# A change to a kernel

A Trainium2 kernel in raw Bass. Each change is traced through the code before it is run; then its result is given, and at the end why.

## The inputs

From the reference program:

~~~python
kernel_name = 'mk_conv_preact_d1_conv_nhwc768_28fe0a'
_drawn_inputs = setup_inputs
def setup_inputs(seed: int = 0):
    np.random.seed(seed)
    _w = jnp.asarray
    def _rec_inputs():
        import jax
        import jax.numpy as jnp
        _gk = jax.random.key(seed)
        x = -4.65e-05 + 0.9999 * jax.random.normal(jax.random.fold_in(_gk, 1), (16, 64, 64, 768), jnp.float32)
        return x
    x = _rec_inputs()
    def _L0_conv_setup():
        import jax, jax.numpy as jnp
        import numpy as np
        B, H, W, D, R, E, K = (16, 64, 64, 768, 16, 4, 3)
        def conv2d(x, w, b):
            y = jax.lax.conv_general_dilated(x, w, window_strides=(1, 1), padding='SAME', dimension_numbers=('NCHW', 'OIHW', 'NCHW'))
            return y + b[None, :, None, None]
        key = jax.random.key(seed)
        ks = jax.random.split(key, 6)
        return {'x': jax.random.normal(ks[0], (B, H, W, D), jnp.float32), 'conv1_w': jax.random.normal(ks[1], (R, D, 1, 1), jnp.float32) * 0.02, 'conv1_b': jnp.zeros((R,), jnp.float32), 'convl_w': jax.random.normal(ks[2], (R, R, K, K), jnp.float32) * 0.05, 'convl_b': jnp.zeros((R,), jnp.float32), 'conv2_w': jax.random.normal(ks[3], (D, R, 1, 1), jnp.float32) * 0.05, 'conv2_b': jnp.zeros((D,), jnp.float32), 'H_w': jax.random.normal(ks[4], (E, R), jnp.float32) * 0.1, 'H_b': jnp.zeros((E,), jnp.float32)}
    _L0_conv_all = _L0_conv_setup()
    _L0_conv_in = {k: v for k, v in _L0_conv_all.items() if k in ('conv1_w', 'conv1_b', 'convl_w', 'convl_b', 'conv2_w', 'conv2_b', 'H_w', 'H_b', )}
    del _L0_conv_all
    return {
        "x": x,
        "L0_conv_conv1_w": _L0_conv_in["conv1_w"],
        "L0_conv_conv1_b": _L0_conv_in["conv1_b"],
        "L0_conv_convl_w": _L0_conv_in["convl_w"],
        "L0_conv_convl_b": _L0_conv_in["convl_b"],
        "L0_conv_conv2_w": _L0_conv_in["conv2_w"],
        "L0_conv_conv2_b": _L0_conv_in["conv2_b"],
        "L0_conv_H_w": _L0_conv_in["H_w"],
        "L0_conv_H_b": _L0_conv_in["H_b"],
    }
def setup_inputs(seed=0):
    import zlib
    import numpy as np
    out = dict(_drawn_inputs(seed))
    spreads = {'L0_conv_conv1_b': (0.0, 0.372),
     'L0_conv_convl_b': (0.0, 0.283),
     'L0_conv_conv2_b': (0.0, 0.1),
     'L0_conv_H_b': (0.0, 0.8)}
    factors = {'L0_conv_H_w': 8.0}
    for name, (base, spread) in spreads.items():
        noise = np.random.default_rng([zlib.crc32(name.encode()), seed]).standard_normal(out[name].shape)
        drawn = base * np.exp(spread * noise) if base else spread * noise
        out[name] = jnp.asarray(drawn.astype(out[name].dtype))
    for name, factor in factors.items():
        out[name] = (out[name] * factor).astype(out[name].dtype)
    return out
~~~

## The kernel

This version passes the check below. Parts that the changes do not touch are left out, as marked.

~~~python
from contextlib import ExitStack
import concourse.bass as bass
from concourse import mybir
F32 = mybir.dt.float32
F32R = mybir.dt.float32r
ALU = mybir.AluOpType
ACT = mybir.ActivationFunctionType
AX = mybir.AxisListType
P = 128
B, HH, WW, D = 16, 64, 64, 768
R, E = 16, 4
G = 32
CG = D // G
KB = D // P
NH = P // R
NB = HH // NH
PIX = NB * WW
QN = 4
TILES = HH * WW // P
SPS = TILES // QN
CHUNKS = SPS // 2
SLOTS = 12
LOW = 8
# ... lines 24 to 31 stand in the diff
UP, HERE, DOWN, FROM_ABOVE, FROM_BELOW, TOP, BOTTOM = range(7)
MAT_ROW_TAP = [LEFT, MID, RIGHT, LEFT, RIGHT, LEFT_EDGE, RIGHT_EDGE]
SAME, ABOVE, BELOW, FIRST, LAST = range(5)
MAT_MASK = [SAME, SAME, SAME, ABOVE, BELOW, FIRST, LAST]
def resize_taps():
    coef = []
    for e in range(E):
# ... lines 39 to 41 left out
        for d in (-1, 0, 1):
            inner = {-1: 0.0, 0: 0.0, 1: 0.0}
            first = last = 0.0
            for k in sampled:
                at = (k + d + 0.5) / f - 0.5
# ... lines 47 to 61 left out
def column_ranges(ax):
    return {LEFT: (slice(1, WW), slice(0, WW - 1)), MID: (slice(0, WW), slice(0, WW)),
            RIGHT: (slice(0, WW - 1), slice(1, WW)), LEFT_EDGE: (slice(0, 1), slice(0, 1)),
            RIGHT_EDGE: (slice(WW - 1, WW), slice(WW - 1, WW))}[ax]
def blk_ranges(m):
    return {UP: (slice(1, NB), slice(0, NB - 1)), HERE: (slice(0, NB), slice(0, NB)),
# ... lines 68 to 74 stand in the diff
    out_v = out.rearrange(slots_of, q=QN, p=2, j=4, bb=2)
    coef = resize_taps()
    ctx = ExitStack()
    scratch = ExitStack()
    with ctx:
        def sb(name, shape, dt=F32, stack=ctx):
            return stack.enter_context(nc.sbuf_tensor(name, shape, dt))
        def sem(name):
            return ctx.enter_context(nc.semaphore(name))
# ... lines 84 to 95 stand in the diff
        w1T = sb("w1T", [P, KB, R], stack=scratch)
# ... lines 97 to 123 stand in the diff
        all_one = sb("all_one", [P, P], F32R)
        w2_raw = sb("w2_raw", [P, KB, R])
        row_kind = sb("row_kind", [P, 4])
        w2_rep = sb("w2_rep", [P, KB, P])
# ... lines 128 to 134 stand in the diff
        add_ps = flat_ps[:, 0:2, 0:D]
        spread_ps = flat_ps[:, 2, :].rearrange("p (n c) -> p n c", n=2)
        img_v = img_ps[:, :].rearrange("p (k w) -> p k w", w=WW)
# ... lines 138 to 152 stand in the diff
        projected = sem("projected")
        moments_summed = sem("moments_summed")
        variance_ready = sem("variance_ready")
        deviation_ready = sem("deviation_ready")
        w1_ready = sem("w1_ready")
        xc_copied = sem("xc_copied")
        vector_step = sem("vector_step")
        pool_step = sem("pool_step")
        logits_done = sem("logits_done")
        logits_max = sem("logits_max")
# ... lines 163 to 175 stand in the diff
        lo_ready = sem("lo_ready")
        spread_done = sem("spread_done")
        es4_ready = sem("es4_ready")
        expanded = sem("expanded")
        added = sem("added")
        stored = [sem(f"stored{n}") for n in range(LOW)]
        block = ctx.enter_context(nc.Block())
        @block.sync
        def _(sp):
            def load(sample, i, n):
                p, j = slot_place(i)
                sp.dma_start(slot(n), x_v[sample, p, j]).then_inc(loaded[n], 16)
            def load_sample(loop, turn, first):
                for i in range(SPS):
                    at = SPS * turn + i
                    if not (first and at < SLOTS):
                        if i % 2 == 0:
# ... lines 193 to 199 stand in the diff
            with sp.Fori(1, LOOPS) as loop:
                for turn in range(TURNS):
                    load_sample(loop, turn, False)
            load_sample(LOOPS, 0, False)
            def store(order, sample, i):
                p, j = slot_place(i)
                sp.wait_ge(added, order * TILES + (i + 1) * QN)
                sp.dma_start(out_v[sample, p, j], slot(i)).then_inc(stored[i], 16)
            def reload(order, sample, i):
                sp.wait_ge(stored[i], order * 16 + 16)
# ... lines 210 to 222 left out
            for i in range(SPS):
                sp.wait_ge(stored[i], 16 * B)
        @block.gpsimd
        def _(pool):
            done = [0]
            def link(ins):
# ... lines 229 to 299 stand in the diff
                            xT_ps[:, buf, q, half * P:(half + 1) * P],
                            slot((SPS * turn + 2 * c + half) % SLOTS)[:, q, k * P:(k + 1) * P], ident[:, :])
                last.then_inc(transposed, 1)
            def project_step(loop, turn, step):
                c, k = divmod(step, KB)
                n = turn * STEPS + step
                pe.wait_ge(xT_copied, loop * (TURNS * STEPS) + n + 1)
                for q in range(QN):
                    last = nc.tensor.matmul(
                        img_ps[32 * q:32 * q + 32, 2 * P * (c // 2):2 * P * (c // 2 + 1)],
                        w1[:, k, c % 2, :], xT[:, n % XT, q, :],
# ... lines 311 to 321 stand in the diff
                pe.wait_ge(w1_ready, loop * TURNS + turn + 1)
                for step in range(STEPS):
                    ahead = step + LEAD
                    if ahead < STEPS:
                        transpose_step(loop, turn, ahead)
                    elif more:
                        if turn + 1 < TURNS:
                            transpose_step(loop, turn + 1, ahead - STEPS)
                        else:
                            transpose_step(loop + 1, 0, ahead - STEPS)
                    project_step(loop, turn, step)
            for step in range(LEAD):
                transpose_step(0, 0, step)
            project_sample(0, 0, True)
            project_sample(0, 1, True)
            project_sample(0, 2, True)
            with pe.Fori(1, LOOPS) as loop:
# ... lines 339 to 355 stand in the diff
                        img_v[:, blk_out, col_out], band[:, m, ax].rearrange("p h r -> p (h r)"),
                        xc_v[:, order, blk_in, col_in],
                        start=((m, ax) == CONV[0]), stop=((m, ax) == CONV[-1]))
                return last
            def spread_sample(order):
                pe.wait_ge(hi_ready, order + 1)
                pe.wait_ge(lo_ready, order + 1)
                for q in range(QN):
                    if q >= 2:
                        pe.wait_ge(es4_ready, order * QN + q - 1)
# ... lines 366 to 368 left out
            def expand_slot(order, i):
                p, j = slot_place(i)
                for q in range(QN):
                    n = i * QN + q
                    if i == 0:
                        pe.wait_ge(es4_ready, order * QN + q + 1)
                    if not (isinstance(order, int) and order == 0 and n < 2):
                        pe.wait_ge(added, order * TILES + n - 1)
                    for part in (slice(0, 512), slice(512, D)):
                        nc.tensor.matmul(add_ps[:, n % 2, part], all_one[:, :], b2[:, part], start=True, stop=False)
                        last = nc.tensor.matmul(add_ps[:, n % 2, part], es4[:, q, j * P:(j + 1) * P], w2[:, p, part],
                                                start=False, stop=True)
                    last.then_inc(expanded, 1)
            def expand_sample(order, following):
# ... lines 383 to 397 stand in the diff
                spread_sample(order)
                expand_sample(order, order + 1)
            spread_sample(B - 1)
# ... lines 401 to 413 stand in the diff
                act.wait_ge(projected, loop * (TURNS * STEPS) + (turn + 1) * STEPS)
                if isinstance(loop, int) and loop == LOOPS:
                    sample, at = B - 1, 0
                else:
                    sample, at = loop * TURNS + turn, loop * TURNS + turn + 1
                nc.scalar.activation(xc[:, at, :], img_ps[:, :], ACT.Identity, bias=bias_1[:, 1:2],
                                     accum_out=pooled[:, bass.ds(sample, 1)] if not isinstance(sample, int)
                                     else pooled[:, sample:sample + 1]).then_inc(xc_copied, 1)
            for turn in range(TURNS):
                project_sample(0, turn)
            with act.Fori(1, LOOPS) as loop:
                for turn in range(TURNS):
                    project_sample(loop, turn)
            project_sample(LOOPS, 0)
            act.wait_ge(logits_max, 1)
            nc.scalar.activation(gate[:, 3, :], gate[:, 0, :], ACT.Exp, bias=gate[:, 2, 0:1]).then_inc(logits_exp, 1)
            def split_sample(order):
                act.wait_ge(conv_done, order + 1)
                nc.scalar.activation(es_hi[:, :], img_ps[:, :], ACT.Identity,
                                     bias=bias_es[:, bass.ds(order, 1)]).then_inc(hi_ready, 1)
                for q in range(QN):
                    act.wait_ge(spread_done, order * QN + q + 1)
                    nc.scalar.copy(es4[:, q, :], spread_ps[:, q % 2, :]).then_inc(es4_ready, 1)
# ... lines 437 to 440 left out
        def _(dve):
            done = [0]
            base = [0]
            def link(ins):
                done[0] += 1
                ins.then_inc(vector_step, 1)
                dve.wait_ge(vector_step, base[0] + done[0])
            dve.wait_ge(consts_ready, 1)
# ... lines 449 to 455 stand in the diff
                    for a in range(NT):
                        fresh = True
                        for d in range(3):
                            c = coef[e][d][a]
                            if c == 0.0:
                                continue
                            if fresh:
                                link(nc.vector.tensor_scalar(rows_of[:, a], wl[:, d], c, None, ALU.mult))
                            else:
                                link(nc.vector.scalar_tensor_tensor(rows_of[:, a], wl[:, d], c, rows_of[:, a],
                                                                    ALU.mult, ALU.add))
                            fresh = False
                        if fresh:
                            link(nc.vector.memset(rows_of[:, a], 0.0))
                    for a in range(NT):
                        fresh = True
                        into = experts[:, e, :, a, :]
                        for d in range(3):
                            c = coef[e][d][a]
                            if c == 0.0:
                                continue
                            if fresh:
                                link(nc.vector.tensor_scalar(into, rows_of[:, :, d, :], c, None, ALU.mult))
                            else:
                                link(nc.vector.scalar_tensor_tensor(into, rows_of[:, :, d, :], c, into,
                                                                    ALU.mult, ALU.add))
# ... lines 482 to 508 stand in the diff
                                             AX.X, ALU.add))
                link(nc.vector.tensor_tensor(tmp, mean, mean, ALU.mult))
                link(nc.vector.tensor_tensor(var, mean_sq, tmp, ALU.subtract))
                nc.vector.tensor_scalar(var, var, 0.0, GN_EPS, ALU.max, ALU.add).then_inc(variance_ready, 1)
                dve.wait_ge(deviation_ready, loop * TURNS + turn + 1)
                link(nc.vector.reciprocal(inv, dev))
                link(nc.vector.tensor_tensor(tmp, inv, inv, ALU.mult))
                link(nc.vector.tensor_tensor(tmp, tmp, var, ALU.mult))
# ... lines 517 to 524 stand in the diff
                                                    accum_out=sums[:, 0:1]))
                link(nc.vector.tensor_tensor(bias_1[:, 1:2], bias_1[:, 0:1], sums[:, 0:1], ALU.subtract))
                for p in range(2):
                    ins = nc.vector.tensor_tensor(w1[:, :, p, p * R:(p + 1) * R], w1T[:, :, :],
                                                  of_channel[:, :].unsqueeze(2).broadcast_to([P, KB, R]), ALU.mult)
                ins.then_inc(w1_ready, 1)
            for turn in range(TURNS):
# ... lines 532 to 538 stand in the diff
                    take_stats(loop, turn)
                    fold_norm(loop, turn)
            assert done[0] - start == LINKS, done[0] - start
# ... lines 542 to 547 stand in the diff
            link(nc.vector.tensor_reduce(neg_max, logits, AX.X, ALU.max, negate=True))
            nc.vector.memset(rank, 0.0).then_inc(logits_max, 1)
            for j in range(E):
                dve.wait_ge(logits_max, 1)
# ... lines 552 to 561 left out
            nc.vector.tensor_tensor(gate_diag[:, :, :], gate_of.unsqueeze(1).broadcast_to([B, B, E]),
                                    ident[0:B, 0:B].unsqueeze(2).broadcast_to([B, B, E]), ALU.mult).then_inc(gate_rows, 1)
            dve.wait_ge(gates_spread, 1)
            table = misc_ps[:, 64:64 + B * E].rearrange("p (e b) -> p b e", e=E)
            whole = float(P * CHUNKS * 2)
            nc.vector.tensor_scalar(gates[:, 0, :], table[:, B - 1, :], whole, None, ALU.mult)
            link(nc.vector.tensor_scalar(gates[:, 1:B, :], table[:, 0:B - 1, :], whole, None, ALU.mult))
# ... lines 569 to 620 stand in the diff
                    uses = -(-(B * SPS - i) // SLOTS)
                    dve.wait_ge(loaded[i], (order + uses) * 16)
                    for q in range(QN):
                        n = i * QN + q
# ... lines 625 to 638 stand in the diff
def kernel(**inputs):
    import numpy as np
    import concourse.bacc as bacc
# ... lines 642 to 653 left out
~~~

## The check

Each version is built for the chip and then run in the instruction-level simulator with its race detector on. The run must end, and the outputs must be finite and agree with the reference within bounds. A version can fail by a data race, a semaphore race, a deadlock, NaN or inf, wrong values, a read of memory that it has not written, or a refusal by the build. The simulator fills memory that was never written with NaN and refuses most reads of bytes that still belong to an earlier tile.

## Change 1, to the kernel above

~~~diff
--- before.py
+++ after.py
@@ -24,8 +24,12 @@
 TURNS = 3
 LOOPS = (B - 1) // TURNS
 STEPS = CHUNKS * KB
-XT = 3
-LEAD = 3
+XT_PS = 3
+XT = 6
+LEAD = KB
+BATCHES = [(0, 2), (2, 1), (3, 1)]
+MOMENT_OPS = 2
+FOLD_OPS = 13
 GN_EPS = 1e-5
 LEFT, MID, RIGHT, LEFT_EDGE, RIGHT_EDGE = range(5)
 NT = 5
@@ -68,7 +72,8 @@
             DOWN: (slice(0, NB - 1), slice(1, NB)), FROM_ABOVE: (slice(0, 1), slice(NB - 1, NB)),
             FROM_BELOW: (slice(NB - 1, NB), slice(0, 1)), TOP: (slice(0, 1), slice(0, 1)),
             BOTTOM: (slice(NB - 1, NB), slice(NB - 1, NB))}[m]
-CONV = [(HERE, MID)] + [(m, a) for m in range(7) for a in range(NT) if (m, a) != (HERE, MID)]
+MAT_ORDER = [HERE, UP, DOWN, FROM_ABOVE, FROM_BELOW, TOP, BOTTOM]
+CONV = [(m, a) for m in MAT_ORDER for a in (MID, LEFT, RIGHT, LEFT_EDGE, RIGHT_EDGE)]
 def program(nc, x, conv1_w, conv1_b, convl_w, convl_b, conv2_w, conv2_b, H_w, H_b, out):
     slots_of = "b (q p j bb) w c -> b p j (bb w) q c"
     x_v = x.rearrange(slots_of, q=QN, p=2, j=4, bb=2)
@@ -84,12 +89,7 @@
         x_low = sb("x_low", [P, LOW, QN, D])
         xc = sb("xc", [P, B, PIX])
         ident = sb("ident", [P, P])
-        masks = sb("masks", [P, 5, NH, R])
-        experts = sb("experts", [P, E, NT, NT, R])
         pooled = sb("pooled", [P, B])
-        gates = sb("gates", [P, B, E])
-        bias_l = sb("bias_l", [P, 1])
-        bias_es = sb("bias_es", [P, B])
         small = sb("small", [P, 2, G])
         x_high = sb("x_high", [P, SLOTS - LOW, QN, D], stack=scratch)
         xT = sb("xT", [P, XT, QN, 2 * P], stack=scratch)
@@ -97,27 +97,27 @@
         w1 = sb("w1", [P, KB, 2, 2 * R], stack=scratch)
         group_sum = sb("group_sum", [P, G], stack=scratch)
         group_of = sb("group_of", [P, KB, G], stack=scratch)
-        stats = sb("stats", [P, CHUNKS, G, 6], stack=scratch)
-        moments = sb("moments", [P, CHUNKS, 2, G, 2], stack=scratch)
+        stats = sb("stats", [P, G, 6], stack=scratch)
+        moments = sb("moments", [P, len(BATCHES), 2, G, 2], stack=scratch)
         ones = sb("ones", [P, P], stack=scratch)
         norm = sb("norm", [P, 6, G], stack=scratch)
-        picked = sb("picked", [P, KB, G], stack=scratch)
         of_channel = sb("of_channel", [P, KB], stack=scratch)
         bias_1 = sb("bias_1", [P, 2], stack=scratch)
         sums = sb("sums", [P, 2], stack=scratch)
-        gate_w = sb("gate_w", [P, E], stack=scratch)
-        gate_b = sb("gate_b", [R, E], stack=scratch)
-        w1_rep, other = (x_high[:, SLOTS - LOW - 1, i, :] for i in range(2))
-        wl_raw = other[:, 0:R * 9].rearrange("p (o k) -> p o k", k=9)
-        rows_of = other[:, R * 9:R * 9 + NT * 3 * R].rearrange("p (a d o) -> p a d o", a=NT, d=3)
-        gate = x_high[0:B, 0, 0, 0:8 * E].rearrange("b (i e) -> b i e", i=8)
-        gate_diag = x_high[0:B, 0, 1, 0:B * E].rearrange("b (s e) -> b s e", s=B)
+        picked = stats[:, :, :].rearrange("p g t -> p (g t)").rearrange("p (k g) -> p k g", k=KB)
+        w1_rep = x_high[:, SLOTS - LOW - 1, 0, :]
+        gate = xT[0:B, 0, 0, 0:8 * E].rearrange("b (i e) -> b i e", i=8)
+        gate_diag = xT[0:B, 1, 0, 0:B * E].rearrange("b (s e) -> b s e", s=B)
         scratch.close()
-        taps = sb("taps", [P, NT, NT, R])
-        band = sb("band", [P, 7, NT, NH, R])
-        es_hi = sb("es_hi", [P, PIX], F32R)
-        es_lo = sb("es_lo", [P, PIX], F32R)
-        es4 = sb("es4", [P, QN, PIX], F32R)
+        masks = sb("masks", [P, 5, NH, R])
+        experts = sb("experts", [P, E, NT, NT, R])
+        gates = sb("gates", [P, B, E])
+        bias_l = sb("bias_l", [P, 1])
+        bias_es = sb("bias_es", [P, B])
+        gate_w = sb("gate_w", [P, E])
+        gate_b = sb("gate_b", [R, E])
+        wl_raw = sb("wl_raw", [P, R, 9])
+        rows_of = sb("rows_of", [P, NT, 3, R])
         spread = sb("spread", [P, QN, 2, P], F32R)
         w2 = sb("w2", [P, 2, D], F32R)
         b2 = sb("b2", [P, D], F32R)
@@ -128,7 +128,12 @@
         w2_hi = sb("w2_hi", [P, D], F32R)
         w2_lo = sb("w2_lo", [P, D])
         b2_raw = sb("b2_raw", [P, D])
-        xT_ps = ctx.enter_context(nc.psum_tensor("xT_ps", [P, XT, QN, 2 * P], F32))
+        taps = sb("taps", [P, NT, NT, R])
+        es_hi = sb("es_hi", [P, PIX], F32R)
+        es_lo = sb("es_lo", [P, PIX], F32R)
+        band = sb("band", [P, 7, NT, NH, R])
+        es4 = sb("es4", [P, QN, PIX], F32R)
+        xT_ps = ctx.enter_context(nc.psum_tensor("xT_ps", [P, XT_PS, QN, 2 * P], F32))
         img_ps = ctx.enter_context(nc.psum_tensor("img_ps", [P, PIX], F32))
         misc_ps = ctx.enter_context(nc.psum_tensor("misc_ps", [P, 512], F32))
         flat_ps = xT_ps[:, :, :, :].rearrange("p n q c -> p n (q c)")
@@ -138,15 +143,14 @@
         xc_v = xc[:, :, :].rearrange("p b (k w) -> p b k w", w=WW)
         def slot(n):
             return x_low[:, n] if n < LOW else x_high[:, n - LOW]
-        def chunk(n):
-            half = x_low[:, n:n + 2] if n < LOW else x_high[:, n - LOW:n - LOW + 2]
-            return half.rearrange("p s q c -> p (s q) c")
+        def tiles_of(n, count):
+            part = x_low[:, n:n + count] if n < LOW else x_high[:, n - LOW:n - LOW + count]
+            return part.rearrange("p s q c -> p (s q) c")
         loaded = [sem(f"loaded{n}") for n in range(SLOTS)]
         weights_in = sem("weights_in")
         consts_ready = sem("consts_ready")
-        weights_ready = sem("weights_ready")
+        w1_laid_out = sem("w1_laid_out")
         w1_in_psum = sem("w1_in_psum")
-        raw_used = sem("raw_used")
         stats_taken = sem("stats_taken")
         transposed = sem("transposed")
         xT_copied = sem("xT_copied")
@@ -163,13 +167,15 @@
         logits_exp = sem("logits_exp")
         gates_spread = sem("gates_spread")
         gate_rows = sem("gate_rows")
+        masks_ready = sem("masks_ready")
+        bias_zero = sem("bias_zero")
+        late_weights_in = sem("late_weights_in")
         gates_ready = sem("gates_ready")
         w2_in = sem("w2_in")
         w2_replicated = sem("w2_replicated")
         w2_transposed = sem("w2_transposed")
         w2_ready = sem("w2_ready")
         high_free = sem("high_free")
-        taps_ready = sem("taps_ready")
         band_ready = sem("band_ready")
         conv_done = sem("conv_done")
         hi_ready = sem("hi_ready")
@@ -193,7 +199,7 @@
                             last = (at - SLOTS) // 2 + 1
                             sp.wait_ge(transposed, loop * (TURNS * STEPS) + last * KB)
                     if first and at == SLOTS - 1:
-                        sp.wait_ge(raw_used, 1)
+                        sp.wait_ge(w1_laid_out, 1)
                     load(loop * TURNS + turn, i, at % SLOTS)
             for turn in range(TURNS):
                 load_sample(0, turn, True)
@@ -229,71 +235,44 @@
                 done[0] += 1
                 ins.then_inc(pool_step, 1)
                 pool.wait_ge(pool_step, done[0])
-            wl_v = convl_w.rearrange("o i y x -> i o (y x)")
-            w1_v = conv1_w.rearrange("r c y x -> r (c y x)")
-            for h in range(NH):
-                rows = slice(R * h, R * h + R)
-                pool.dma_start(w1_rep[rows, :], w1_v).then_inc(weights_in, 16)
-                pool.dma_start(wl_raw[rows, :, :], wl_v).then_inc(weights_in, 16)
-                pool.dma_start(bias_l[rows, :], convl_b.unsqueeze(1)).then_inc(weights_in, 16)
-                pool.dma_start(bias_1[rows, 0:1], conv1_b.unsqueeze(1)).then_inc(weights_in, 16)
-                pool.dma_start(gate_w[rows, :], H_w.rearrange("e r -> r e"),
-                               allow_slow_non_contiguous=True).then_inc(weights_in, 16)
-            pool.dma_start(gate_b[:, :], H_b.partition_broadcast(R)).then_inc(weights_in, 16)
+            def keep_where(tile, base, pattern, per_partition):
+                link(nc.gpsimd.affine_select(out=tile, in_=tile, compare_op=ALU.is_ge, fill=0.0, base=base,
+                                             pattern=pattern, channel_multiplier=per_partition))
             link(nc.gpsimd.memset(ident[:, :], 0.0))
             link(nc.gpsimd.affine_select(out=ident[:, :], in_=ident[:, :], compare_op=ALU.not_equal, fill=1.0,
                                          base=0, pattern=[[-1, P]], channel_multiplier=1))
             link(nc.gpsimd.memset(group_of[:, :, :], 1.0))
-            link(nc.gpsimd.affine_select(out=group_of[:, :, :], in_=group_of[:, :, :], compare_op=ALU.is_ge, fill=0.0,
-                                         base=0, pattern=[[P, KB], [-CG, G]], channel_multiplier=1))
-            link(nc.gpsimd.affine_select(out=group_of[:, :, :], in_=group_of[:, :, :], compare_op=ALU.is_ge, fill=0.0,
-                                         base=CG - 1, pattern=[[-P, KB], [CG, G]], channel_multiplier=-1))
-            link(nc.gpsimd.memset(masks[:, :, :, :], 1.0))
-            for kind, shift in ((SAME, 0), (ABOVE, -1), (BELOW, 1), (FIRST, 0), (LAST, 0)):
-                m = masks[:, kind]
-                link(nc.gpsimd.affine_select(out=m, in_=m, compare_op=ALU.is_ge, fill=0.0, base=-R * shift,
-                                             pattern=[[-R, NH], [0, R]], channel_multiplier=1))
-                link(nc.gpsimd.affine_select(out=m, in_=m, compare_op=ALU.is_ge, fill=0.0, base=R * shift + R - 1,
-                                             pattern=[[R, NH], [0, R]], channel_multiplier=-1))
-            link(nc.gpsimd.memset(masks[:, FIRST, 1:NH], 0.0))
-            link(nc.gpsimd.memset(masks[:, LAST, 0:NH - 1], 0.0))
+            keep_where(group_of[:, :, :], 0, [[P, KB], [-CG, G]], 1)
+            keep_where(group_of[:, :, :], CG - 1, [[-P, KB], [CG, G]], -1)
             link(nc.gpsimd.memset(ones[:, :], 1.0 / (P * CHUNKS * 2)))
             nc.gpsimd.memset(w1[:, :, :, :], 0.0).then_inc(consts_ready, 1)
             pool.wait_ge(high_free, 1)
-            pool.dma_start(w2_raw[:, :, :], conv2_w.rearrange("(k c) r y x -> c k (r y x)", k=KB)).then_inc(w2_in, 16)
             link(nc.gpsimd.memset(b2_raw[:, :], 0.0))
-            for row in (0, 32):
-                pool.dma_start(b2_raw[row:row + 1, :], conv2_b.unsqueeze(0)).then_inc(w2_in, 16)
-            def bands(order):
-                pool.wait_ge(taps_ready, order + 1)
-                for m in range(7):
-                    full = [P, NT, NH, R]
-                    ins = nc.gpsimd.tensor_tensor(
-                        out=band[:, m], in0=taps[:, MAT_ROW_TAP[m]].unsqueeze(2).broadcast_to(full),
-                        in1=masks[:, MAT_MASK[m]].unsqueeze(1).broadcast_to(full), op=ALU.mult)
-                ins.then_inc(band_ready, 1)
-            bands(0)
-            with pool.Fori(0, B - 1) as order:
-                pool.wait_ge(conv_done, order + 1)
-                bands(order + 1)
+            nc.gpsimd.memset(masks[:, LAST, 0:1], 0.0).then_inc(bias_zero, 1)
+            link(nc.gpsimd.memset(masks[:, :, :, :], 1.0))
+            for kind, shift in ((SAME, 0), (ABOVE, -1), (BELOW, 1), (FIRST, 0), (LAST, 0)):
+                keep_where(masks[:, kind], -R * shift, [[-R, NH], [0, R]], 1)
+                keep_where(masks[:, kind], R * shift + R - 1, [[R, NH], [0, R]], -1)
+            link(nc.gpsimd.memset(masks[:, FIRST, 1:NH], 0.0))
+            nc.gpsimd.memset(masks[:, LAST, 0:NH - 1], 0.0).then_inc(masks_ready, 1)
         @block.tensor
         def _(pe):
             pe.wait_ge(consts_ready, 1)
-            pe.wait_ge(weights_in, (5 * NH + 1) * 16)
+            pe.wait_ge(weights_in, 2 * NH * 16)
             for k in range(KB):
                 last = nc.tensor.transpose(flat_ps[:, 0, k * P:(k + 1) * P], w1_rep[:, k * P:(k + 1) * P], ident[:, :])
             last.then_inc(w1_in_psum, 1)
-            pe.wait_ge(weights_ready, 1)
+            pe.wait_ge(w1_laid_out, 1)
             def transpose_step(loop, turn, step):
                 c, k = divmod(step, KB)
                 n = turn * STEPS + step
-                buf = n % XT
+                buf = n % XT_PS
                 if k == 0:
                     for s in (2 * c, 2 * c + 1):
                         at = SPS * turn + s
                         pe.wait_ge(loaded[at % SLOTS], loop * 32 + (at // SLOTS + 1) * 16)
-                if not (isinstance(loop, int) and loop == 0 and n < XT):
-                    pe.wait_ge(xT_copied, loop * (TURNS * STEPS) + n - XT + 1)
+                if not (isinstance(loop, int) and loop == 0 and n < XT_PS):
+                    pe.wait_ge(xT_copied, loop * (TURNS * STEPS) + n - XT_PS + 1)
                 for q in range(QN):
                     for half in range(2):
                         last = nc.tensor.transpose(
@@ -311,11 +290,12 @@
                         start=(c % 2 == 0 and k == 0), stop=(c % 2 == 1 and k == KB - 1))
                 last.then_inc(projected, 1)
             def sum_moments(loop, turn):
-                for c in range(CHUNKS):
-                    pe.wait_ge(stats_taken, loop * (TURNS * CHUNKS) + turn * CHUNKS + c + 1)
+                count = len(BATCHES)
+                for i in range(count):
+                    pe.wait_ge(stats_taken, loop * (TURNS * count) + turn * count + i + 1)
                     last = nc.tensor.matmul(misc_ps[:, 0:4 * G], ones[:, :],
-                                            moments[:, c].rearrange("p m g t -> p (m g t)"),
-                                            start=(c == 0), stop=(c == CHUNKS - 1))
+                                            moments[:, i].rearrange("p m g t -> p (m g t)"),
+                                            start=(i == 0), stop=(i == count - 1))
                 last.then_inc(moments_summed, 1)
             def project_sample(loop, turn, more):
                 sum_moments(loop, turn)
@@ -339,17 +319,19 @@
                 for turn in range(TURNS):
                     project_sample(loop, turn, True)
             project_sample(LOOPS, 0, False)
+            pe.wait_ge(w2_replicated, 1)
             pe.wait_ge(xc_copied, B)
+            for k in range(KB):
+                last = nc.tensor.transpose(flat_ps[:, 0, k * P:(k + 1) * P], w2_rep[:, k, :], ident[:, :])
+            last.then_inc(w2_transposed, 1)
             nc.tensor.matmul(misc_ps[0:B, 0:E], pooled[:, :], gate_w[:, :], start=True, stop=True).then_inc(logits_done, 1)
             pe.wait_ge(gate_rows, 1)
             nc.tensor.matmul(misc_ps[:, 64:64 + B * E], ones[0:B, :], gate_diag[:, :, :].rearrange("p b e -> p (b e)"),
                              start=True, stop=True).then_inc(gates_spread, 1)
-            pe.wait_ge(w2_replicated, 1)
-            for k in range(KB):
-                last = nc.tensor.transpose(flat_ps[:, 0, k * P:(k + 1) * P], w2_rep[:, k, :], ident[:, :])
-            last.then_inc(w2_transposed, 1)
             def conv_part(order, part):
                 for m, ax in part:
+                    if ax == MID:
+                        pe.wait_ge(band_ready, order * 7 + MAT_ORDER.index(m) + 1)
                     blk_out, blk_in = blk_ranges(m)
                     col_out, col_in = column_ranges(ax)
                     last = nc.tensor.matmul(
@@ -383,15 +365,12 @@
                 for i in range(SPS):
                     expand_slot(order, i)
                     if following is not None and 3 <= i < 7:
-                        if i == 3:
-                            pe.wait_ge(band_ready, order + 2)
                         share = -(-len(CONV) // 4)
                         last = conv_part(following, CONV[(i - 3) * share:(i - 2) * share])
                         if i == 6:
                             last.then_inc(conv_done, 1)
+            conv_part(0, CONV).then_inc(conv_done, 1)
             pe.wait_ge(w2_ready, 1)
-            pe.wait_ge(band_ready, 1)
-            conv_part(0, CONV).then_inc(conv_done, 1)
             spread_sample(0)
             expand_sample(0, 1)
             with pe.Fori(1, B - 1) as order:
@@ -401,13 +380,34 @@
             expand_sample(B - 1, None)
         @block.scalar
         def _(act):
+            w1_v = conv1_w.rearrange("r c y x -> r (c y x)")
+            for h in range(NH):
+                rows = slice(R * h, R * h + R)
+                act.dma_start(w1_rep[rows, :], w1_v).then_inc(weights_in, 16)
+                act.dma_start(bias_1[rows, 0:1], conv1_b.unsqueeze(1)).then_inc(weights_in, 16)
+            def late_weights():
+                act.wait_ge(bias_zero, 1)
+                for row in (0, 32):
+                    act.dma_start(b2_raw[row:row + 1, :], conv2_b.unsqueeze(0)).then_inc(late_weights_in, 16)
+                act.dma_start(w2_raw[:, :, :], conv2_w.rearrange("(k c) r y x -> c k (r y x)", k=KB)
+                              ).then_inc(late_weights_in, 16)
+                act.dma_start(gate_b[:, :], H_b.partition_broadcast(R)).then_inc(late_weights_in, 16)
+                for h in range(NH):
+                    rows = slice(R * h, R * h + R)
+                    act.dma_start(wl_raw[rows, :, :], convl_w.rearrange("o i y x -> i o (y x)")
+                                  ).then_inc(late_weights_in, 16)
+                    act.dma_start(bias_l[rows, :], convl_b.unsqueeze(1)).then_inc(late_weights_in, 16)
+                    act.dma_start(gate_w[rows, :], H_w.rearrange("e r -> r e"),
+                                  allow_slow_non_contiguous=True).then_inc(late_weights_in, 16)
             def project_sample(loop, turn):
                 for step in range(STEPS):
                     n = turn * STEPS + step
                     act.wait_ge(transposed, loop * (TURNS * STEPS) + n + 1)
+                    if isinstance(loop, int) and loop == LOOPS and step == LEAD:
+                        late_weights()
                     if not (isinstance(loop, int) and loop == 0 and n < XT):
                         act.wait_ge(projected, loop * (TURNS * STEPS) + n - XT + 1)
-                    nc.scalar.copy(xT[:, n % XT], xT_ps[:, n % XT]).then_inc(xT_copied, 1)
+                    nc.scalar.copy(xT[:, n % XT], xT_ps[:, n % XT_PS]).then_inc(xT_copied, 1)
                     if step == LEAD - 1:
                         act.wait_ge(variance_ready, loop * TURNS + turn + 1)
                         nc.scalar.activation(norm[:, 1, :], norm[:, 0, :], ACT.Sqrt).then_inc(deviation_ready, 1)
@@ -449,7 +449,7 @@
             dve.wait_ge(w1_in_psum, 1)
             nc.vector.tensor_copy(w1T[:, :, :], flat_ps[:, 0, 0:D].rearrange("p (k m) -> p k m", k=KB)[:, :, 0:R])
             link(nc.vector.tensor_reduce(group_sum[:, :], w1_rep.rearrange("p (g c) -> p g c", g=G), AX.X, ALU.add))
-            nc.vector.memset(sums[:, :], 0.0).then_inc(weights_ready, 1)
+            nc.vector.memset(sums[:, :], 0.0).then_inc(w1_laid_out, 1)
             def expert_taps():
                 wl = wl_raw[:, :, :].rearrange("p o (y x) -> p y x o", y=3)
                 for e in range(E):
@@ -482,27 +482,27 @@
                             fresh = False
                         if fresh:
                             link(nc.vector.memset(into, 0.0))
-            expert_taps()
-            nc.vector.memset(bias_1[:, 1:2], 0.0).then_inc(raw_used, 1)
             mean, mean_sq = small[:, 0, :], small[:, 1, :]
             var, dev, inv, tmp = (norm[:, i, :] for i in range(4))
             rs, rs_mean = norm[:, 4, :], norm[:, 5, :]
             def take_stats(loop, turn):
-                for c in range(CHUNKS):
-                    for s in (2 * c, 2 * c + 1):
-                        at = SPS * turn + s
-                        dve.wait_ge(loaded[at % SLOTS], loop * 32 + (at // SLOTS + 1) * 16)
-                    tiles = chunk((SPS * turn + 2 * c) % SLOTS)
+                for i, (c, count) in enumerate(BATCHES):
+                    at = SPS * turn + 2 * c
+                    for s in range(at, at + 2 * count):
+                        dve.wait_ge(loaded[s % SLOTS], loop * 32 + (s // SLOTS + 1) * 16)
+                    tiles = tiles_of(at % SLOTS, 2 * count)
                     for g in range(G):
-                        ins = nc.vector.bn_stats(stats[:, c, g, :], tiles[:, :, g * CG:(g + 1) * CG])
-                    if c == 0 and not (isinstance(loop, int) and loop == 0 and turn == 0):
+                        ins = nc.vector.bn_stats(stats[:, g, :], tiles[:, :, g * CG:(g + 1) * CG])
+                    link(ins)
+                    if i == 0 and not (isinstance(loop, int) and loop == 0 and turn == 0):
                         dve.wait_ge(moments_summed, loop * TURNS + turn)
-                    link(ins)
-                    by_half = stats[:, c].rearrange("p g (t s) -> p g t s", t=2)
-                    nc.vector.tensor_copy(moments[:, c, 0], by_half[:, :, :, 1])
-                    link(nc.vector.tensor_tensor(moments[:, c, 1], by_half[:, :, :, 1], by_half[:, :, :, 1], ALU.mult))
-                    nc.vector.scalar_tensor_tensor(moments[:, c, 1], by_half[:, :, :, 2], 1.0 / (2 * QN * CG // 2),
-                                                   moments[:, c, 1], ALU.mult, ALU.add).then_inc(stats_taken, 1)
+                    by_half = stats[:, :, :].rearrange("p g (t s) -> p g t s", t=2)
+                    half_mean, half_m2 = by_half[:, :, :, 1], by_half[:, :, :, 2]
+                    nc.vector.tensor_scalar(moments[:, i, 0], half_mean, float(count), None, ALU.mult)
+                    link(nc.vector.scalar_tensor_tensor(moments[:, i, 1], half_mean, float(count), half_mean,
+                                                        ALU.mult, ALU.mult))
+                    nc.vector.scalar_tensor_tensor(moments[:, i, 1], half_m2, 1.0 / (QN * CG),
+                                                   moments[:, i, 1], ALU.mult, ALU.add).then_inc(stats_taken, 1)
             def fold_norm(loop, turn):
                 dve.wait_ge(moments_summed, loop * TURNS + turn + 1)
                 link(nc.vector.tensor_reduce(small[:, :, :], misc_ps[:, 0:4 * G].rearrange("p (m g t) -> p m g t", m=2, t=2),
@@ -517,8 +517,8 @@
                 link(nc.vector.tensor_scalar(tmp, tmp, -0.5, 1.5, ALU.mult, ALU.add))
                 link(nc.vector.tensor_tensor(rs, inv, tmp, ALU.mult))
                 link(nc.vector.tensor_tensor(rs_mean, rs, mean, ALU.mult))
-                link(nc.vector.tensor_tensor(picked[:, :, :], rs.unsqueeze(1).broadcast_to([P, KB, G]), group_of[:, :, :], ALU.mult))
-                link(nc.vector.tensor_reduce(of_channel[:, :], picked[:, :, :], AX.X, ALU.add))
+                link(nc.vector.tensor_tensor(picked, rs.unsqueeze(1).broadcast_to([P, KB, G]), group_of[:, :, :], ALU.mult))
+                link(nc.vector.tensor_reduce(of_channel[:, :], picked, AX.X, ALU.add))
                 if not (isinstance(loop, int) and loop == 0 and turn == 0):
                     dve.wait_ge(xc_copied, loop * TURNS + turn)
                 link(nc.vector.scalar_tensor_tensor(tmp, rs_mean, 1.0, group_sum[:, :], ALU.mult, ALU.mult,
@@ -532,7 +532,7 @@
                 take_stats(0, turn)
                 fold_norm(0, turn)
             start = done[0]
-            LINKS = TURNS * (2 * CHUNKS + 13)
+            LINKS = TURNS * (MOMENT_OPS * len(BATCHES) + FOLD_OPS)
             with dve.Fori(1, LOOPS) as loop:
                 base[0] = (loop - 1) * LINKS
                 for turn in range(TURNS):
@@ -542,6 +542,24 @@
             base[0] = (LOOPS - 2) * LINKS
             take_stats(LOOPS, 0)
             fold_norm(LOOPS, 0)
+            nc.vector.memset(small[:, 0, 0:1], 0.0).then_inc(high_free, 1)
+            dve.wait_ge(late_weights_in, (4 + 3 * NH) * 16)
+            nc.vector.tensor_copy(w2_rep[:, :, :].rearrange("p k (n r) -> p k n r", n=NH),
+                                  w2_raw[:, :, :].unsqueeze(2).broadcast_to([P, KB, NH, R])).then_inc(w2_replicated, 1)
+            nc.vector.memset(all_one[:, :].bitcast(F32), 1.0)
+            link(nc.vector.memset(spread[:, :, :, :].bitcast(F32), 0.0))
+            for q in range(QN):
+                own = ident[:, 2 * R * q:2 * R * (q + 1)]
+                for part in range(4):
+                    nc.vector.tensor_copy(spread[:, q, part // 2, 2 * R * part:2 * R * (part + 1)], own)
+            link(nc.vector.tensor_copy(b2[:, :], b2_raw[:, :]))
+            nc.vector.tensor_tensor(b2[32:64, :], b2_raw[32:64, :], b2[32:64, :].bitcast(F32), ALU.subtract)
+            expert_taps()
+            dve.wait_ge(masks_ready, 1)
+            for p in range(2):
+                for part in range(2):
+                    link(nc.vector.tensor_tensor(row_kind[:, 2 * p + part:2 * p + part + 1],
+                                                 masks[:, SAME, 2 * part + p, 0:1], masks[:, SAME, 4 + 2 * part + p, 0:1], ALU.add))
             logits, rank, neg_max, expo, gate_of = gate[:, 0, :], gate[:, 1, :], gate[:, 2, 0:1], gate[:, 3, :], gate[:, 4, :]
             dve.wait_ge(logits_done, 1)
             link(nc.vector.scalar_tensor_tensor(logits, misc_ps[0:B, 0:E], 1.0 / (HH * WW), gate_b[:, :], ALU.mult, ALU.add))
@@ -569,52 +587,40 @@
             link(nc.vector.tensor_reduce(bias_es[:, :], gates[:, :, :], AX.X, ALU.add))
             link(nc.vector.tensor_scalar(bias_es[:, :], bias_es[:, :], bias_l[:, 0:1], None, ALU.mult))
             nc.vector.memset(small[:, 0, 0:1], 0.0).then_inc(gates_ready, 1)
-            nc.vector.memset(small[:, 0, 1:2], 0.0).then_inc(high_free, 1)
-            dve.wait_ge(w2_in, 3 * 16)
-            full = [P, KB, NH, R]
-            nc.vector.tensor_copy(w2_rep[:, :, :].rearrange("p k (n r) -> p k n r", n=NH),
-                                  w2_raw[:, :, :].unsqueeze(2).broadcast_to(full)).then_inc(w2_replicated, 1)
-            for p in range(2):
-                for part in range(2):
-                    link(nc.vector.tensor_tensor(row_kind[:, 2 * p + part:2 * p + part + 1],
-                                                 masks[:, SAME, 2 * part + p, 0:1], masks[:, SAME, 4 + 2 * part + p, 0:1], ALU.add))
-            nc.vector.memset(all_one[:, :].bitcast(F32), 1.0)
-            link(nc.vector.memset(spread[:, :, :, :].bitcast(F32), 0.0))
-            for q in range(QN):
-                own = ident[:, 2 * R * q:2 * R * (q + 1)]
-                for part in range(4):
-                    nc.vector.tensor_copy(spread[:, q, part // 2, 2 * R * part:2 * R * (part + 1)], own)
+            def make_bands(order):
+                flat = "p a x r -> p (a x r)"
+                all_e = taps[:, :, :, :].rearrange(flat)
+                for e in range(E):
+                    g, of_e = gates[:, order, e:e + 1], experts[:, e].rearrange(flat)
+                    if e == 0:
+                        link(nc.vector.tensor_scalar(all_e, of_e, g, None, ALU.mult))
+                    else:
+                        link(nc.vector.scalar_tensor_tensor(all_e, of_e, g, all_e, ALU.mult, ALU.add))
+                for m in MAT_ORDER:
+                    full = [P, NT, NH, R]
+                    nc.vector.tensor_tensor(band[:, m], taps[:, MAT_ROW_TAP[m]].unsqueeze(2).broadcast_to(full),
+                                            masks[:, MAT_MASK[m]].unsqueeze(1).broadcast_to(full),
+                                            ALU.mult).then_inc(band_ready, 1)
+            make_bands(0)
             dve.wait_ge(w2_transposed, 1)
             link(nc.vector.tensor_copy(w2_hi[:, :], flat_ps[:, 0, 0:D]))
             link(nc.vector.tensor_tensor(w2_lo[:, :], flat_ps[:, 0, 0:D], w2_hi[:, :].bitcast(F32), ALU.subtract))
             w2_part = w2_rep[:, :, :].rearrange("p k m -> p (k m)")
             for p in range(2):
                 link(nc.vector.tensor_scalar(w2_part, w2_lo[:, :], row_kind[:, 2 * p + 1:2 * p + 2], None, ALU.mult))
-                link(nc.vector.scalar_tensor_tensor(w2[:, p, :], w2_hi[:, :].bitcast(F32), row_kind[:, 2 * p:2 * p + 1],
-                                                    w2_part, ALU.mult, ALU.add))
-            link(nc.vector.tensor_copy(b2[:, :], b2_raw[:, :]))
-            nc.vector.tensor_tensor(b2[32:64, :], b2_raw[32:64, :], b2[32:64, :].bitcast(F32),
-                                    ALU.subtract).then_inc(w2_ready, 1)
-            def gated_taps(order):
-                for e in range(E):
-                    g = gates[:, order, e:e + 1]
-                    flat = "p a x r -> p (a x r)"
-                    of_e, all_e = experts[:, e].rearrange(flat), taps[:, :, :, :].rearrange(flat)
-                    if e == 0:
-                        ins = nc.vector.tensor_scalar(all_e, of_e, g, None, ALU.mult)
-                    else:
-                        ins = nc.vector.scalar_tensor_tensor(all_e, of_e, g, all_e, ALU.mult, ALU.add)
-                    if e < E - 1:
-                        link(ins)
-                ins.then_inc(taps_ready, 1)
+                ins = nc.vector.scalar_tensor_tensor(w2[:, p, :], w2_hi[:, :].bitcast(F32), row_kind[:, 2 * p:2 * p + 1],
+                                                     w2_part, ALU.mult, ALU.add)
+                if p == 0:
+                    link(ins)
+            ins.then_inc(w2_ready, 1)
             def low_half(order):
                 dve.wait_ge(hi_ready, order + 1)
                 nc.vector.scalar_tensor_tensor(es_lo[:, :], img_ps[:, :], bias_es[:, bass.ds(order, 1)],
                                                es_hi[:, :].bitcast(F32), ALU.add, ALU.subtract).then_inc(lo_ready, 1)
             def add_sample(order, more):
                 if more:
-                    dve.wait_ge(band_ready, order + 1)
-                    gated_taps(order + 1)
+                    dve.wait_ge(conv_done, order + 1)
+                    make_bands(order + 1)
                 for i in range(SPS):
                     if more and i == SPS - 1:
                         low_half(order + 1)
@@ -625,14 +631,13 @@
                         dve.wait_ge(expanded, order * TILES + n + 1)
                         nc.vector.tensor_tensor(slot(i)[:, q, :], slot(i)[:, q, :], add_ps[:, n % 2, :],
                                                 ALU.add).then_inc(added, 1)
-            gated_taps(0)
             low_half(0)
             start, before = done[0], base[0]
             with dve.Fori(0, B - 1) as order:
-                base[0] = before + order * (E - 1)
+                base[0] = before + order * E
                 add_sample(order, True)
-            assert done[0] - start == E - 1
-            base[0] = before + (B - 2) * (E - 1)
+            assert done[0] - start == E
+            base[0] = before + (B - 2) * E
             add_sample(B - 1, False)
 _INPUTS = ["x", "L0_conv_conv1_w", "L0_conv_conv1_b", "L0_conv_convl_w", "L0_conv_convl_b",
            "L0_conv_conv2_w", "L0_conv_conv2_b", "L0_conv_H_w", "L0_conv_H_b"]
~~~

### Trace

1. The hunks in order.
 - Constants: `XT_PS = 3`, `XT = 6`, `LEAD = KB`, `BATCHES`, `MOMENT_OPS`, `FOLD_OPS`.
 - `CONV` is reordered by `MAT_ORDER`.
 - Allocation: `masks`, `experts`, `gates`, `bias_l`, `bias_es`, `gate_w`, `gate_b`, `wl_raw` and `rows_of` move behind `scratch.close()`. `stats`, `moments` and `picked` shrink or alias. `gate` and `gate_diag` move into `xT`. `xT_ps` keeps 3 buffers.
 - Semaphores: `w1_laid_out`, `masks_ready`, `bias_zero` and `late_weights_in` come in; `raw_used`, `weights_ready` and `taps_ready` go.
 - Sync: the load of slot 11 waits on `w1_laid_out`.
 - Pool: its DMAs and the bands go; masks are built after `high_free`.
 - PE: the transposes use `XT_PS`, moments go by batch, the w2 transposes come earlier, and the convolution waits on `band_ready` per matrix.
 - Scalar: issues weight DMAs early and late; copies between `xT_ps[:, n % XT_PS]` and `xT[:, n % XT]`.
 - Vector: batched stats, late weight preparation, `make_bands`, new link counts.

2. Space. Persistent per partition: `x_low` 98304, `xc` 32768, `ident` 512, `pooled` 64, `small` 256, sum 131904. Scratch: `x_high` 49152, `xT` 6·4·256·4 = 24576, `w1T` 384, `w1` 1536, `group_sum` 128, `group_of` 768, `stats` 768, `moments` 1536, `ones` 512, `norm` 768, `of_channel` 24, `bias_1` 8, `sums` 8, sum 80168. The total is 212072. The Trainium skill, on the SBUF page, gives about 208 KiB usable, about 212,800; about 700 bytes remain, enough for rounding three small tensors up to 32 bytes. The overlay after the close ends with `es4` at 69172, below 80168. PSUM holds 6 + 1 + 1 = 8 banks. Space closes.

3. Start-up. Is `w1_rep` safe in slot 11? The scalar queue sends 8·2 DMAs, so `weights_in` reaches 256, and PE waits for `2 * NH * 16` = 256. The vector reduction reads `w1_rep` after `w1_in_psum`, is linked, and then `w1_laid_out` rises. Sync waits `sp.wait_ge(w1_laid_out, 1)` before filling slot 11. Closed.

4. Stats. `BATCHES` covers chunks 0-1, 2 and 3. Sample 0 uses slots 0-3, 4-5 and 6-7. Sample 1 begins at 8: slots 8-11, then 0-1 and 2-3. Sample 2 begins at 16: slots 4-7, 8-9 and 10-11. None straddles slot 8 or wraps. Weights 2, 1 and 1 sum to 4 chunks, matching `1.0 / (P * CHUNKS * 2)`. Two links per batch times 3, plus 13, matches `LINKS`. The single `stats` buffer is read and rewritten by the vector engine alone, whose queue is in order. `moments` batch 0 is rewritten only after `moments_summed`. Nothing fails here.

5. The transpose pipeline at the first trips. TILES = 32, SPS = 8, CHUNKS = 4, KB = 6, so STEPS = 24, and LEAD = 6. PE first issues transposes 0 to 5. For n = 3 it waits `xT_copied` ≥ 3-3+1 = 1, for n = 5 it waits ≥ 3. Scalar copies n = 0..5 without waiting on `projected`, since n < XT. At step 5 it waits `variance_ready`, which needs `moments_summed`; PE reaches `sum_moments` after transpose 5, whose wait of 3 is met by then. The start does not block.

6. A middle trip. At project step 10 PE issues transpose 16, waiting `xT_copied` ≥ 14. Copy 13 needs `projected` ≥ 13-6+1 = 8, and PE has incremented 10 times. `project_step` then waits `xT_copied` ≥ 11. The middle runs.

7. The last trips of sample 0. In `project_sample(0, 0, True)` the look-ahead crosses into turn 1 from step 18: `ahead` = 24 calls `transpose_step(0, 1, 0)`, n = 24.
 - step 18: waits `xT_copied` ≥ 24-3+1 = 22.
 - step 19: n = 25, waits ≥ 23.
 - step 20: n = 26, waits ≥ 24. Copy 23 needs `projected` ≥ 18, already met.
 - step 21: n = 27, waits `pe.wait_ge(xT_copied, loop * (TURNS * STEPS) + n - XT_PS + 1)`, which is ≥ 25.
 Who makes the 25th increment? Turn 0 of the scalar loop makes exactly 24. The 25th is the copy at step 0 of turn 1.

8. Can scalar get there? After its 24 copies it executes, outside the step loop, `act.wait_ge(projected, loop * (TURNS * STEPS) + (turn + 1) * STEPS)`, which is `projected` ≥ 24. Only after it and the `xc` activation does `project_sample(0, 1)` begin.
 What is `projected` while PE stands at step 21? In the PE loop, `transpose_step(loop, turn + 1, ahead - STEPS)` precedes `project_step(loop, turn, step)`. Steps 0 to 20 have been projected, so the value is 21. Steps 21, 22 and 23 lie behind PE's own wait.
 Scalar needs 24 and has 21; PE needs 25 and has 24. The two waits form a cycle.

9. Could another agent break the cycle? `xT_copied` rises only on the scalar copies into `xT`, and `projected` rises only on PE's last matmul of each project step. Vector and Pool touch neither. PE's queue may pull weight loads ahead, but a wait in the instruction stream still holds the following matmuls, which keep program order. The load waits do not matter: chunk 0 of sample 1 was already waited for at n = 24, since k = 0 there.
 Did the old constants have this cycle? With LEAD = 3 and three buffers, step 23 reaches n = 26 and waits ≥ 24, which scalar meets before its `projected` wait. The deeper look-ahead with `XT_PS` still 3 creates the demand for 25.

10. Remaining places, briefly. `late_weights` waits `bias_zero`, behind `high_free` and the vector's last fold. That fold needs `deviation_ready` from step 5, issued before the wait at step 6, so there is no cycle. `gate` and `gate_diag` in `xT` are written after `logits_done`, behind every projection, and `band` overwrites them only after the gates are formed. The per-matrix wait `order * 7 + MAT_ORDER.index(m) + 1` matches seven increments per `make_bands`. `late_weights_in` counts 4 + 24 = 28 DMAs, matching `(4 + 3 * NH) * 16`.

11. Weighing. Space, start-up and stats show no earlier fault. The cycle of steps 7 and 8 is met in sample 0, at project step 21, and does not depend on timing. The forecast is a hang of PE against scalar, with the other engines then stopping behind them.

Verdict before the run: it deadlocks (chance of passing: 2 in 100).

### Result

The version failed with a data race.

~~~text
RaceCondition: Single-core race (core 0)
WRITE(x_low) without proper synchronization with prior op READ(x_low) which is DVE instruction #4, but this WRITE is only synchronized with DVE instructions through #3. The current op is SDMA packets on HWDGE queue of SP (qSPDynamicHW) engines 0,1,2,3,4,5,6,7,8,9,10,11,12,13,14,15 (#12 on engine 0).
Prior Instruction I-4800 : DVE BNStats wait:S[loaded3]>=16 out=[dt.float32@stats_set:[[192, 128], [1, 6]]] in=[dt.float32@x_low_set:[[24576, 128], [768, 16], [1, 24]]] 
Current Instruction I-66 :  SP DMACopy wait:S[transposed]>=6 out=[dt.float32@x_low_set:[[24576, 128], [768, 4], [1, 768]]] in=[dt.float32@in_x_set+3342336:[[768, 128], [786432, 4], [1, 768]]] queue=qSPDynamicHW mode=Copy oob_is_err=True cce_op=AluOpType.bypass single_packet=False ant_dge_precooked=True  update:S[loaded0]+=16
~~~

## Trying a fix

The message sets the refill of slot 0 by SP (`update:S[loaded0]+=16`, waiting only for `transposed` >= 6) against a DVE BNStats still reading `x_low`. At `at` = 12, `last` is 1, so the wait is `1 * KB` = 6. With `LEAD = KB`, PE issues transposes 0 to 5 before `project_sample`, hence before `sum_moments` waits for `stats_taken`. Formerly transpose 5 came at project step 2, behind `sum_moments`, so the count also covered the statistics. The same early crossing recurs for chunk 0 of every later sample. A repair must put the sixth transpose of a sample behind its `sum_moments`. A `stats_taken` wait on SP would do that alone, but the cycle of trace steps 7 and 8 would remain: at step 21 PE needs 25 copies, Scalar needs 24 projections. `LEAD = XT_PS` mends both.

~~~diff
--- before.py
+++ after.py
@@ -27,5 +27,5 @@
 XT_PS = 3
 XT = 6
-LEAD = KB
+LEAD = XT_PS
 BATCHES = [(0, 2), (2, 1), (3, 1)]
 MOMENT_OPS = 2
~~~

With a lead of 3, transpose 5 of each sample follows `sum_moments`, so `transposed` again covers all three batches. At step 23 PE reaches n = 26 and waits for 24 copies, which Scalar makes before its projection wait. `late_weights` moves to step 3, after `deviation_ready` at step 2, so it adds no cycle. Space and link counts stay. Later phases never ran: the unlinked rewrites of `stats`, `taps` and `masks` on one engine remain a risk. Chance of passing: 77 in 100.

The patched version failed with a data race.

~~~text
RaceCondition: Single-core race (core 0)
WRITE(stats) without proper synchronization with prior op READ(stats) which is DVE instruction #38, but this WRITE is only synchronized with DVE instructions through #37.
Prior Instruction I-4830 : DVE TensorScalarPtr wait:S[vector_step]>=3 out=[dt.float32@moments_set+64:[[384, 128], [1, 64]]] in=[dt.float32@stats_set+2:[[192, 128], [3, 64]], 0.010416666666666666, dt.float32@moments_set+64:[[384, 128], [1, 64]]] op0=AluOpType.mult reverse0=False op1=AluOpType.add reverse1=False apply_transpose=False is_tensor_scalar_addr=False is_scalar_tensor_tensor=True is_tensor_tensor_scan=False negate_second_output=False  update:S[stats_taken]++1
Current Instruction I-4833 : DVE BNStats wait:S[loaded5]>=16 out=[dt.float32@stats_set:[[192, 128], [1, 6]]] in=[dt.float32@x_low_set+12288:[[24576, 128], [768, 8], [1, 24]]] 
~~~

### A second try, on top of the first

The first fault is gone and a hidden one shows; its cause stands. `TensorScalarPtr` #38, reading `stats` at offset 2 and raising `stats_taken`, is batch 0's last operation. The current BNStats, waiting for `loaded5`, starts batch 1 by rewriting `stats`, and nothing waited for #38: the last link covers only #37. The change shrank `stats` from one slice per chunk to one buffer, so this recurs at every batch border. The vector engine must wait for its own `stats_taken` count, 3 per sample, before rewriting. A link would change `LINKS`. The same slip stands in Pool: the `bias_zero` memset of `masks[:, LAST, 0:1]` is overwritten by the unlinked-to `memset(masks)`; a wait for `bias_zero` mends it. `taps` needs none: `conv_done` follows all seven `band_ready` waits.

~~~diff
--- before.py
+++ after.py
@@ -250,4 +250,5 @@
             link(nc.gpsimd.memset(b2_raw[:, :], 0.0))
             nc.gpsimd.memset(masks[:, LAST, 0:1], 0.0).then_inc(bias_zero, 1)
+            pool.wait_ge(bias_zero, 1)
             link(nc.gpsimd.memset(masks[:, :, :, :], 1.0))
             for kind, shift in ((SAME, 0), (ABOVE, -1), (BELOW, 1), (FIRST, 0), (LAST, 0)):
@@ -504,4 +505,5 @@
                     nc.vector.scalar_tensor_tensor(moments[:, i, 1], half_m2, 1.0 / (QN * CG),
                                                    moments[:, i, 1], ALU.mult, ALU.add).then_inc(stats_taken, 1)
+                    dve.wait_ge(stats_taken, loop * (TURNS * len(BATCHES)) + turn * len(BATCHES) + i + 1)
             def fold_norm(loop, turn):
                 dve.wait_ge(moments_summed, loop * TURNS + turn + 1)
~~~

Each batch now ends only when its last read of `stats` is complete, and the count loop * 9 + turn * 3 + i + 1 equals the increments made by then, so the wait cannot hang. Pool's wait likewise names its own preceding memset. `LINKS` stays 3 * (2 * 3 + 13) = 57. The remaining unlinked vector operations touch separate bytes or precede a covering wait. A fault in the late weights or the band phase, which has not yet run, is the main risk. Chance of passing: 80 in 100.

The patched version passed the check.

The pass shows both reported orders supplied; the patched version was not run on a chip. `LEAD = XT_PS` restores a lead of 3 and gives up the deeper look-ahead; six `xT` buffers remain. Pool's wait was not tested alone.
"must put the sixth transpose" is too strong: waiting on SP suffices against the race.
"at every batch border" is false: between samples, `fold_norm` links cover the last read, so the third wait of each sample is redundant.

## Why change 1 failed

The rule comes from the message and the code: a buffer may be refilled only after every reader. Before the change, `sum_moments` stood between a sample's third and sixth transposes, so one count vouched for both readers. On a chip nothing else orders the refill either, so statistics could read new data; no chip was run.

The second rule is the check's: a compute engine that rewrites a buffer with new data needs a wait or an explicit drain that covers its own last read. One `stats` slice per chunk and the links of `fold_norm` had supplied it.

The trace in hindsight. No step tested the refill against the vector reads. Step 3 followed the sync load only for slot 11. Step 4 ended "Nothing fails here", which took the order of slot reuse for granted, and it closed the reuse of the single `stats` buffer on queue order alone; the second run refuted that. The printed `sp.wait_ge(transposed, ... last * KB)` beside step 5's six transposes before `sum_moments` would have shown the first race.

Steps 7 and 8 recount correctly, and step 9's "The load waits do not matter" holds for PE's own waits. The cycle was never reached in a run, since the race was reported first, and the patched version's lead of 3 removes it. Step 11's "Space, start-up and stats show no earlier fault" was false: the slot 0 refill comes long before project step 21.

To carry over. When a change deepens a look-ahead, list every reader of each refilled buffer and check that the refill's wait still implies all of them, including readers that were covered only because the signalling engine used to wait for them first. When it shrinks a buffer, check the last read before each rewrite for a wait, on the same engine too.
